# A change to a kernel

A Trainium2 kernel in Tile. Each change is traced through the code before it is run; then its result is given, and at the end why.

## The inputs

From the reference program:

~~~python
kernel_name = 'mk_cond_resid_d2_seqx_r2_36115d'
_drawn_inputs = setup_inputs
def setup_inputs(seed: int=0):
    np.random.seed(seed)
    _w = jnp.asarray
    def _rec_inputs():
        import jax
        import jax.numpy as jnp
        _rk = jax.random.key(seed)
        x = -7.109e-05 + 0.9999 * jax.random.normal(jax.random.fold_in(_rk, 1), (32, 128, 1024), jnp.float32)
        _lenS = 128 - jax.random.randint(jax.random.fold_in(_rk, 7), (32,), 0, max(1, 128 // 4) + 1, jnp.int32)
        _lenS2 = 128 - jax.random.randint(jax.random.fold_in(_rk, 8), (32,), 0, max(1, 128 // 4) + 1, jnp.int32)
        itok_B_1_198 = jax.random.randint(jax.random.fold_in(_rk, 11), (32,), 1, 199, jnp.int32)
        cond_1 = jax.random.uniform(jax.random.fold_in(_rk, 12), (32, 1), jnp.float32, 0.0, 1.37214)
        return (x, itok_B_1_198, cond_1)
    x, itok_B_1_198, cond_1 = _rec_inputs()
    def _L0_cond_setup():
        import jax, jax.numpy as jnp
        import numpy as np
        B, C, T = (128, 128, 1024)
        S, D = (200, 128)
        key = jax.random.key(seed)
        k1, k2, k3 = jax.random.split(key, 3)
        x = jax.random.normal(k1, (B, C, T), dtype=jnp.float32)
        conditions = jax.random.randint(k2, (B,), 0, S, dtype=jnp.int64)
        weights = jax.random.normal(k3, (S, C, D), dtype=jnp.float32) / jnp.sqrt(jnp.float32(C))
        return {'x': x, 'conditions': conditions, 'weights': weights}
    _L0_cond_all = _L0_cond_setup()
    _L0_cond_in = {k: v for k, v in _L0_cond_all.items() if k in ('weights',)}
    del _L0_cond_all
    def _L1_cond_setup():
        import jax, jax.numpy as jnp
        import numpy as np
        B, S, D_MODEL, NHEAD = (4, 1024, 1024, 16)
        HEAD_DIM = D_MODEL // NHEAD
        key = jax.random.key(seed)
        ks = jax.random.split(key, 6)
        scale = 1.0 / np.sqrt(D_MODEL)
        return {'hidden_states': jax.random.normal(ks[0], (B, S, D_MODEL), dtype=jnp.float32), 'attention_precision': jax.random.uniform(ks[1], (B, 1, 1), dtype=jnp.float32, minval=0.5, maxval=2.0), 'Wq': jax.random.normal(ks[2], (D_MODEL, D_MODEL), dtype=jnp.float32) * scale, 'Wk': jax.random.normal(ks[3], (D_MODEL, D_MODEL), dtype=jnp.float32) * scale, 'Wv': jax.random.normal(ks[4], (D_MODEL, D_MODEL), dtype=jnp.float32) * scale, 'Wo': jax.random.normal(ks[5], (D_MODEL, D_MODEL), dtype=jnp.float32) * scale}
    _L1_cond_all = _L1_cond_setup()
    _L1_cond_in = {k: v for k, v in _L1_cond_all.items() if k in ('Wq', 'Wk', 'Wv', 'Wo')}
    del _L1_cond_all
    return {'x': x, 'itok_B_1_198': itok_B_1_198, 'cond_1': cond_1, 'L0_cond_weights': _L0_cond_in['weights'], 'L1_cond_Wq': _L1_cond_in['Wq'], 'L1_cond_Wk': _L1_cond_in['Wk'], 'L1_cond_Wv': _L1_cond_in['Wv'], 'L1_cond_Wo': _L1_cond_in['Wo']}
def setup_inputs(seed=0):
    import zlib
    import numpy as np
    out = dict(_drawn_inputs(seed))
    spreads = {}
    factors = {}
    for name, (base, spread) in spreads.items():
        noise = np.random.default_rng([zlib.crc32(name.encode()), seed]).standard_normal(out[name].shape)
        drawn = base * np.exp(spread * noise) if base else spread * noise
        out[name] = jnp.asarray(drawn.astype(out[name].dtype))
    for name, factor in factors.items():
        out[name] = (out[name] * factor).astype(out[name].dtype)
    return out
~~~

## The kernel

This version passes the check below.

~~~python
from contextlib import ExitStack
import numpy as np
import concourse.bass as bass
import concourse.tile as tile
from concourse import bass_isa, mybir
from concourse.bass import ds
from concourse.masks import make_causal_mask, make_identity
from concourse._compat import with_exitstack
F32 = mybir.dt.float32
F16 = mybir.dt.float16
I32 = mybir.dt.int32
U32 = mybir.dt.uint32
AF = mybir.ActivationFunctionType
ALU = mybir.AluOpType
AX = mybir.AxisListType
PSUM = bass.MemoryType.PSUM
P = 128
B = 32
D = 1024
NB = D // P
NH = 16
CB = 2
CT = CB * P
NCH = B // CB
S_TABLE = 200
NEG = -3.0e38
PROJ = 2.0 ** -25
PSC = 2.0 ** 14
@with_exitstack
def cond_attention(ctx: ExitStack, tc: tile.TileContext, x, tok, cond, wtab, wq, wk, wv, wo, out):
    nc = tc.nc
    pe, act, dve, pool, sp = nc.tensor, nc.scalar, nc.vector, nc.gpsimd, nc.sync
    def mkpool(name, bufs, space=None):
        kw = {"space": space} if space is not None else {}
        return ctx.enter_context(tc.tile_pool(name=name, bufs=bufs, **kw))
    const = mkpool("const", 1)
    small = mkpool("small", 4)
    wpool = mkpool("weights", 1)
    xpool = mkpool("xraw", 2)
    gpool = mkpool("gath", 2)
    x1pool = mkpool("x1", 2)
    xhpool = mkpool("x1h", 2)
    qkpool = mkpool("qk", 2)
    vpool = mkpool("v", 6)
    opool = mkpool("o", 1)
    spool = mkpool("s", 3)
    tpool = mkpool("pt", 2)
    ocpool = mkpool("oc", 1)
    outpool = mkpool("outs", 2)
    ps_p = mkpool("ps_p", 2, PSUM)
    ps_l = mkpool("ps_l", 1, PSUM)
    ps_s = mkpool("ps_s", 2, PSUM)
    ps_t = mkpool("ps_t", 2, PSUM)
    ps_o = mkpool("ps_o", 1, PSUM)
    ident = const.tile([P, P], F32, name="ident")
    make_identity(nc, ident)
    mask = const.tile([P, P], F32, name="mask")
    make_causal_mask(nc, mask, mask_val=NEG)
    toks = const.tile([1, B], I32, name="toks")
    sp.dma_start(toks, tok)
    beta = const.tile([P, B], F32, name="beta")
    sp.dma_start(beta, cond.to_broadcast([P, B]))
    regs = {n: wpool.tile([P, NB, 2, D], F16, name=f"w_{n}") for n in "qkvo"}
    def f32view(t, d):
        return t[:, d].rearrange("p a b -> p (a b)").bitcast(F32)
    def pow2(mx, name, keep):
        pl = const if keep else small
        allm = small.tile([P, 1], F32, name=f"allm_{name}", tag="allm")
        pool.partition_all_reduce(allm, mx, P, bass_isa.ReduceOp.max)
        g = small.tile([P, 1], F32, name=f"gm_{name}", tag="gm")
        dve.tensor_scalar(g, allm, 2.0 ** -100, None, ALU.max)
        p2 = small.tile([P, 1], F32, name=f"p2_{name}", tag="p2")
        dve.tensor_scalar(p2.bitcast(I32), g.bitcast(I32), 0x7F800000, None, ALU.bitwise_and)
        inv = pl.tile([P, 1], F32, name=f"inv_{name}", tag=f"inv_{name}" if keep else "inv")
        dve.tensor_scalar(inv, p2, 2.0 ** -14, None, ALU.mult)
        sc = pl.tile([P, 1], F32, name=f"sc_{name}", tag=f"sc_{name}" if keep else "sc")
        dve.reciprocal(sc, inv)
        return sc, inv
    def load_weight(n, src, stage):
        for d in range(NB):
            sp.dma_start(f32view(stage, d), src[:, d, :])
    def prep_weight(n, stage):
        dst = regs[n]
        mx = small.tile([P, NB], F32, name=f"wmx_{n}", tag="wmx")
        for d in range(NB):
            dve.tensor_reduce(mx[:, d : d + 1], f32view(stage, d), AX.X, ALU.max, apply_absolute_value=True)
        m1 = small.tile([P, 1], F32, name=f"wm1_{n}", tag="wm1")
        dve.tensor_reduce(m1, mx, AX.X, ALU.max)
        sc, inv = pow2(m1, f"w{n}", True)
        for d in range(NB):
            src = f32view(stage, d)
            if stage is dst:
                hi = tpool.tile([P, D], F16, name=f"whi_{n}{d}", tag="pt")
                lo = tpool.tile([P, D], F16, name=f"wlo_{n}{d}", tag="pt")
            else:
                hi, lo = dst[:, d, 0, :], dst[:, d, 1, :]
            act.activation(hi, src, AF.Copy, scale=sc)
            dve.scalar_tensor_tensor(lo, src, sc, hi, ALU.mult, ALU.subtract)
            if stage is dst:
                pool.tensor_copy(dst[:, d, 0, :], hi)
                pool.tensor_copy(dst[:, d, 1, :], lo)
        return inv
    chunks = [dict() for _ in range(NCH)]
    def l0_load(i):
        c = chunks[i]
        c["x"], c["w"] = [], []
        for j in range(CB):
            b = i * CB + j
            xr = xpool.tile([P, D], F32, name=f"x_{b}", tag="x")
            sp.dma_start(xr, x[b])
            idx = sp.value_load(toks[0:1, b : b + 1], min_val=0, max_val=S_TABLE - 1)
            wr = gpool.tile([P, P], F32, name=f"wr_{b}", tag="wr")
            sp.dma_start(wr, wtab[ds(idx, 1)].rearrange("o c d -> (o c) d"))
            wi = gpool.tile([P, P], F32, name=f"wi_{b}", tag="wi")
            pool.tensor_tensor(wi, wr, ident, ALU.add)
            c["x"].append(xr)
            c["w"].append(wi)
        c["x1"] = x1pool.tile([P, NB, CT], F32, name=f"x1_{i}", tag="x1")
    def l0_block(i, t):
        c = chunks[i]
        ps = ps_l.tile([P, CT], F32, name=f"psl_{i}_{t}", tag="psl")
        for j in range(CB):
            pe.matmul(ps[:, j * P : (j + 1) * P], c["x"][j][:, t * P : (t + 1) * P], c["w"][j], start=True, stop=True)
        act.copy(c["x1"][:, t, :], ps)
    def l0_split(i):
        c = chunks[i]
        x1 = c["x1"].rearrange("p a b -> p (a b)")
        mx = small.tile([P, 1], F32, name=f"xmx_{i}", tag="xmx")
        dve.tensor_reduce(mx, x1, AX.X, ALU.max, apply_absolute_value=True)
        sc, inv = pow2(mx, f"x{i}", False)
        c["inv"] = inv
        xh = xhpool.tile([P, 2, NB, CT], F16, name=f"xh_{i}", tag="xh")
        act.activation(xh[:, 0].rearrange("p a b -> p (a b)"), x1, AF.Copy, scale=sc)
        dve.scalar_tensor_tensor(
            xh[:, 1].rearrange("p a b -> p (a b)"), x1, sc, xh[:, 0].rearrange("p a b -> p (a b)"), ALU.mult, ALU.subtract
        )
        c["xh"] = xh
        f = small.tile([P, CB], F32, name=f"f_{i}", tag="f")
        dve.tensor_scalar(f, fb[:, i * CB : (i + 1) * CB], inv, inv, ALU.mult, ALU.mult)
        g = small.tile([P, 1], F32, name=f"g_{i}", tag="g")
        dve.tensor_scalar(g, gb, inv, None, ALU.mult)
        c["f"], c["g"] = f, g
    PASSES = ((0, 0), (0, 1), (1, 0))
    def v_slot(i, j, half):
        c = chunks[i]
        ps = ps_p.tile([P, 512], F32, name=f"psv_{i}_{j}_{half}", tag="psp")
        n = 0
        for d in range(NB):
            for a, w in PASSES:
                pe.matmul(
                    ps, c["xh"][:, a, d, j * P : (j + 1) * P], regs["v"][:, d, w, half * 512 : half * 512 + 512],
                    start=n == 0, stop=n == 3 * NB - 1,
                )
                n += 1
        v = vpool.tile([P, 8, 2, 64], F16, name=f"v_{i}_{j}_{half}", tag="v")
        psv = ps.rearrange("p (h e) -> p h e", e=64)
        act.activation(v[:, :, 0, :], psv, AF.Copy, scale=PROJ)
        dve.scalar_tensor_tensor(v[:, :, 1, :], psv, PROJ, v[:, :, 0, :], ALU.mult, ALU.subtract)
        c.setdefault("v", {})[(j, half)] = v
    def qk_alloc(i, g):
        c = chunks[i]
        c[("q", g)] = qkpool.tile([P, 4, CT], F16, name=f"q_{i}_{g}", tag="q")
        c[("kh", g)] = qkpool.tile([P, 4, CT], F16, name=f"kh_{i}_{g}", tag="kh")
        c[("kl", g)] = qkpool.tile([P, 4, CT], F16, name=f"kl_{i}_{g}", tag="kl")
    def qk_slot(i, e, n_):
        c = chunks[i]
        g, j = divmod(e, 2)
        ps = ps_p.tile([P, CT], F32, name=f"ps{n_}_{i}_{e}", tag="psp")
        n = 0
        for d in range(NB):
            for w, a in PASSES:
                pe.matmul(ps, regs[n_][:, d, w, e * P : (e + 1) * P], c["xh"][:, a, d, :], start=n == 0, stop=n == 3 * NB - 1)
                n += 1
        for s in range(2):
            here, other = slice(64 * s, 64 * s + 64), slice(64 - 64 * s, 128 - 64 * s)
            h = 2 * j + s
            if n_ == "q":
                q = c[("q", g)]
                act.activation(q[here, h, :], ps[here, :], AF.Copy, scale=PROJ)
                dve.scalar_tensor_tensor(q[other, h, :], ps[here, :], PROJ, q[here, h, :], ALU.mult, ALU.subtract)
            else:
                kh, kl = c[("kh", g)], c[("kl", g)]
                act.activation(kh[here, h, :], ps[here, :], AF.Copy, scale=PROJ)
                dve.scalar_tensor_tensor(kl[here, h, :], ps[here, :], PROJ, kh[here, h, :], ALU.mult, ALU.subtract)
                dve.tensor_copy(kh[other, h, :], kh[here, h, :])
                dve.tensor_copy(kl[other, h, :], kl[here, h, :])
    def out_slot(i, eo):
        c = chunks[i]
        ps = ps_p.tile([P, CT], F32, name=f"pso_{i}_{eo}", tag="psp")
        n = 0
        for d in range(NB):
            for w, a in PASSES:
                pe.matmul(ps, regs["o"][:, d, w, eo * P : (eo + 1) * P], c["o"][:, a, d, :], start=n == 0, stop=n == 3 * NB - 1)
                n += 1
        if eo % 2 == 0:
            c["os"] = outpool.tile([P, 2, CT], F32, name=f"os_{i}_{eo}", tag="os")
        dve.scalar_tensor_tensor(c["os"][:, eo % 2, :], ps, c["g"], c["x1"][:, eo, :], ALU.mult, ALU.add)
        if eo % 2 == 1:
            sp.dma_start(out[i, :, eo - 1 : eo + 1, :], c["os"])
    def att_s(u):
        i, g, j = u["id"]
        c = chunks[i]
        ps = ps_s.tile([P, 4, P], F32, name=f"pss_{i}_{g}_{j}", tag="pss")
        cols = slice(j * P, (j + 1) * P)
        for h in range(4):
            for n, k in enumerate(("kh", "kl")):
                pe.matmul(ps[:, h, :], c[("q", g)][:, h, cols], c[(k, g)][:, h, cols], start=n == 0, stop=n == 1)
        s = spool.tile([P, 4, P], F32, name=f"s_{i}_{g}_{j}", tag="s")
        dve.scalar_tensor_tensor(s, ps, c["f"][:, j : j + 1], mask.unsqueeze(1).to_broadcast([P, 4, P]), ALU.mult, ALU.add)
        nm = small.tile([P, 4], F32, name=f"nm_{i}_{g}_{j}", tag="nm")
        dve.tensor_reduce(nm, s, AX.X, ALU.max, negate=True)
        sm = small.tile([P, 4], F32, name=f"sm_{i}_{g}_{j}", tag="sm")
        for h in range(4):
            act.activation(s[:, h, :], s[:, h, :], AF.Exp, bias=nm[:, h : h + 1], accum_out=sm[:, h : h + 1])
        r = small.tile([P, 4], F32, name=f"r_{i}_{g}_{j}", tag="r")
        dve.reciprocal(r, sm)
        pool.tensor_tensor(s, s, r.unsqueeze(2).to_broadcast([P, 4, P]), ALU.mult)
        u["s"] = s
    def att_t(u):
        i, g, j = u["id"]
        ps = ps_t.tile([P, 4, P], F32, name=f"pst_{i}_{g}_{j}", tag="pst")
        for h in range(4):
            pe.transpose(ps[:, h, :], u["s"][:, h, :], ident)
        pt = tpool.tile([P, 2, 4, P], F16, name=f"pt_{i}_{g}_{j}", tag="pt")
        act.activation(pt[:, 0], ps, AF.Copy, scale=PSC)
        dve.scalar_tensor_tensor(pt[:, 1], ps, PSC, pt[:, 0], ALU.mult, ALU.subtract)
        u["pt"] = pt
    def att_o(u):
        i, g, j = u["id"]
        c = chunks[i]
        if "o" not in c:
            c["o"] = opool.tile([P, 2, NB, CT], F16, name=f"o_{i}", tag="o")
        v = c["v"][(j, g // 2)]
        ps = ps_o.tile([P, 4, P], F32, name=f"psa_{i}_{g}_{j}", tag="psa")
        for h in range(4):
            vh = v[:, (g % 2) * 4 + h].rearrange("p a e -> p (a e)")
            for n in range(2):
                pe.matmul(ps[:, h, :], vh, u["pt"][:, n, h, :], start=n == 0, stop=n == 1)
        lo = ocpool.tile([64, 4, P], F32, name=f"ol_{i}_{g}_{j}", tag="ol")
        act.activation(lo, ps[64:128], AF.Copy, scale=1.0 / PSC)
        of = lo
        dve.scalar_tensor_tensor(of, ps[0:64], 1.0 / PSC, lo, ALU.mult, ALU.add)
        oh = ocpool.tile([64, 4, P], F16, name=f"oh_{i}_{g}_{j}", tag="oh")
        act.copy(oh, of)
        cols = slice(j * P, (j + 1) * P)
        for s in range(2):
            here = slice(64 * s, 64 * s + 64)
            es = slice(2 * g, 2 * g + 2)
            o = c["o"]
            dve.tensor_tensor(o[here, 1, es, cols], of[:, s::2, :], oh[:, s::2, :], ALU.subtract)
            dve.tensor_copy(o[here, 0, es, cols], oh[:, s::2, :])
    with tc.manual_schedule(engines={mybir.EngineType.PE}):
        l0_load(0)
        load_weight("v", wv, regs["o"])
        l0_load(1)
        load_weight("q", wq, regs["k"])
        for t in range(NB):
            l0_block(0, t)
        iv = prep_weight("v", regs["o"])
        load_weight("k", wk, regs["o"])
        iq = prep_weight("q", regs["k"])
        ik = prep_weight("k", regs["o"])
        load_weight("o", wo, regs["o"])
        fb = const.tile([P, B], F32, name="fb")
        dve.tensor_scalar(fb, beta, 4.0, 2.0 ** 47, ALU.min, ALU.mult)
        dve.tensor_scalar(fb, fb, iq, ik, ALU.mult, ALU.mult)
        io = prep_weight("o", regs["o"])
        gb = const.tile([P, 1], F32, name="gb")
        dve.tensor_scalar(gb, iv, io, 2.0 ** 25, ALU.mult, ALU.mult)
        l0_split(0)
        slot = 0
        pending = []
        def tick():
            nonlocal slot
            slot += 1
            done = 0
            while pending and pending[0][0] <= slot and done < 2:
                _, fn, u, rest = pending.pop(0)
                fn(u)
                done += 1
                if rest:
                    gap, nfn = rest[0]
                    item = [slot + gap, nfn, u, rest[1:]]
                    k = 0
                    while k < len(pending) and pending[k][0] <= item[0]:
                        k += 1
                    pending.insert(k, item)
        def add_unit(i, g, j, at):
            pending.append([slot + at, att_s, {"id": (i, g, j)}, [(3, att_t), (2, att_o)]])
            pending.sort(key=lambda a: a[0])
        l0_todo = []
        def l0_tick():
            if l0_todo:
                l0_todo.pop(0)()
        def queue_l0(i):
            if i < NCH:
                l0_todo.append(lambda: l0_load(i))
                for t in range(NB):
                    l0_todo.append(lambda t=t: l0_block(i, t))
                l0_todo.append(lambda: l0_split(i))
        l0_todo += [lambda t=t: l0_block(1, t) for t in range(NB)] + [lambda: l0_split(1)]
        for i in range(NCH + 1):
            if i < NCH:
                for half in range(2):
                    for j in range(CB):
                        v_slot(i, j, half)
                        tick()
                        tick()
            if i > 0:
                if i == NCH:
                    while pending:
                        tick()
                for eo in range(NB):
                    out_slot(i - 1, eo)
                    tick()
                chunks[i - 1].clear()
                if i < NCH:
                    queue_l0(i + 1)
            if i < NCH:
                for g in range(4):
                    qk_alloc(i, g)
                    for e in (2 * g, 2 * g + 1):
                        for n_ in "qk":
                            qk_slot(i, e, n_)
                            l0_tick()
                            tick()
                    for j in range(CB):
                        add_unit(i, g, j, 1 + 2 * j)
def kernel(x, itok_B_1_198, cond_1, L0_cond_weights, L1_cond_Wq, L1_cond_Wk, L1_cond_Wv, L1_cond_Wo):
    import concourse.bacc as _bacc
    from concourse.bass_utils import run_bass_kernel_spmd as _run
    def wt(w):
        return np.ascontiguousarray(np.asarray(w).T.reshape(NB, P, D).transpose(1, 0, 2))
    arrays = {
        "in_x": np.ascontiguousarray(x),
        "in_tok": np.ascontiguousarray(itok_B_1_198).reshape(1, B),
        "in_cond": np.ascontiguousarray(cond_1).reshape(1, B),
        "in_wtab": np.ascontiguousarray(L0_cond_weights),
        "in_wq": wt(L1_cond_Wq),
        "in_wk": wt(L1_cond_Wk),
        "in_wv": wt(L1_cond_Wv),
        "in_wo": wt(L1_cond_Wo),
    }
    nc = _bacc.Bacc("TRN2", target_bir_lowering=False, num_devices=1, dynamic_dma_scratch_size=1024)
    args = [nc.dram_tensor(n, a.shape, mybir.dt.from_np(a.dtype), kind="ExternalInput").ap() for n, a in arrays.items()]
    out = nc.dram_tensor("out_dram", (NCH, P, NB, CT), F32, kind="ExternalOutput").ap()
    with tile.TileContext(nc) as tc:
        cond_attention(tc, *args, out)
    r = _run(nc, [arrays], core_ids=[0])
    got = r.results[0]["out_dram"]
    got = got.reshape(NCH, P, NB, CB, P).transpose(0, 3, 4, 2, 1)
    return np.ascontiguousarray(got).reshape(B, P, D)
~~~

## The check

Each version is built for the chip and then run in the instruction-level simulator with its race detector on. The run must end, and the outputs must be finite and agree with the reference within bounds. A version can fail by a data race, a semaphore race, a deadlock, NaN or inf, wrong values, a read of memory that it has not written, or a refusal by the build. The simulator fills memory that was never written with NaN and refuses most reads of bytes that still belong to an earlier tile. Tile gives a tile its slot at its first write; tiles of one tag take their slots in the order in which the code first writes them, while other ready work may be reordered; a deadlock over slots is found when the kernel is built.

## Change 1, to the kernel above

~~~diff
--- before.py
+++ after.py
@@ -38,19 +38,18 @@
     wpool = mkpool("weights", 1)
     xpool = mkpool("xraw", 2)
     gpool = mkpool("gath", 2)
-    x1pool = mkpool("x1", 2)
     xhpool = mkpool("x1h", 2)
-    qkpool = mkpool("qk", 2)
+    qkpool = mkpool("qk", 3)
     vpool = mkpool("v", 6)
     opool = mkpool("o", 1)
-    spool = mkpool("s", 3)
-    tpool = mkpool("pt", 2)
+    spool = mkpool("s", 2)
+    ppool = mkpool("p", 2)
+    tpool = mkpool("pt", 3)
     ocpool = mkpool("oc", 1)
     outpool = mkpool("outs", 2)
-    ps_p = mkpool("ps_p", 2, PSUM)
+    ps_p = mkpool("ps_p", 4, PSUM)
     ps_l = mkpool("ps_l", 1, PSUM)
     ps_s = mkpool("ps_s", 2, PSUM)
-    ps_t = mkpool("ps_t", 2, PSUM)
     ps_o = mkpool("ps_o", 1, PSUM)
     ident = const.tile([P, P], F32, name="ident")
     make_identity(nc, ident)
@@ -61,12 +60,17 @@
     beta = const.tile([P, B], F32, name="beta")
     sp.dma_start(beta, cond.to_broadcast([P, B]))
     regs = {n: wpool.tile([P, NB, 2, D], F16, name=f"w_{n}") for n in "qkvo"}
+    x1buf = [const.tile([P, NB, CT], F32, name=f"x1_{k}") for k in range(2)]
     def f32view(t, d):
         return t[:, d].rearrange("p a b -> p (a b)").bitcast(F32)
-    def pow2(mx, name, keep):
+    def bound_all(mx, name):
+        m1 = small.tile([P, 1], F32, name=f"m1_{name}", tag="m1")
+        dve.tensor_reduce(m1, mx, AX.X, ALU.max)
+        allm = small.tile([P, 1], F32, name=f"allm_{name}", tag="allm")
+        pool.partition_all_reduce(allm, m1, P, bass_isa.ReduceOp.max)
+        return allm
+    def pow2(allm, name, keep):
         pl = const if keep else small
-        allm = small.tile([P, 1], F32, name=f"allm_{name}", tag="allm")
-        pool.partition_all_reduce(allm, mx, P, bass_isa.ReduceOp.max)
         g = small.tile([P, 1], F32, name=f"gm_{name}", tag="gm")
         dve.tensor_scalar(g, allm, 2.0 ** -100, None, ALU.max)
         p2 = small.tile([P, 1], F32, name=f"p2_{name}", tag="p2")
@@ -76,32 +80,29 @@
         sc = pl.tile([P, 1], F32, name=f"sc_{name}", tag=f"sc_{name}" if keep else "sc")
         dve.reciprocal(sc, inv)
         return sc, inv
-    def load_weight(n, src, stage):
-        for d in range(NB):
-            sp.dma_start(f32view(stage, d), src[:, d, :])
-    def prep_weight(n, stage):
-        dst = regs[n]
-        mx = small.tile([P, NB], F32, name=f"wmx_{n}", tag="wmx")
-        for d in range(NB):
-            dve.tensor_reduce(mx[:, d : d + 1], f32view(stage, d), AX.X, ALU.max, apply_absolute_value=True)
-        m1 = small.tile([P, 1], F32, name=f"wm1_{n}", tag="wm1")
-        dve.tensor_reduce(m1, mx, AX.X, ALU.max)
-        sc, inv = pow2(m1, f"w{n}", True)
-        for d in range(NB):
-            src = f32view(stage, d)
-            if stage is dst:
-                hi = tpool.tile([P, D], F16, name=f"whi_{n}{d}", tag="pt")
-                lo = tpool.tile([P, D], F16, name=f"wlo_{n}{d}", tag="pt")
-            else:
-                hi, lo = dst[:, d, 0, :], dst[:, d, 1, :]
-            act.activation(hi, src, AF.Copy, scale=sc)
-            dve.scalar_tensor_tensor(lo, src, sc, hi, ALU.mult, ALU.subtract)
-            if stage is dst:
-                pool.tensor_copy(dst[:, d, 0, :], hi)
-                pool.tensor_copy(dst[:, d, 1, :], lo)
-        return inv
+    def load_weight(src, stage, d):
+        sp.dma_start(f32view(stage, d), src[:, d, :])
+    wmx = {n: const.tile([P, NB], F32, name=f"wmx_{n}") for n in "qkvo"}
+    def weight_max(n, stage, d):
+        dve.tensor_reduce(wmx[n][:, d : d + 1], f32view(stage, d), AX.X, ALU.max, apply_absolute_value=True)
+    def weight_sum(n, stage, d):
+        j = outpool.tile([P, D], F16, name=f"junk_{n}{d}", tag="os")
+        act.activation(j, f32view(stage, d), AF.Abs, accum_out=wmx[n][:, d : d + 1])
+    def split_weight(n, stage, sc, d):
+        src = f32view(stage, d)
+        hi, lo = regs[n][:, d, 0, :], regs[n][:, d, 1, :]
+        act.activation(hi, src, AF.Copy, scale=sc)
+        dve.scalar_tensor_tensor(lo, src, sc, hi, ALU.mult, ALU.subtract)
+    def split_in_place(n, sc, d):
+        src = f32view(regs[n], d)
+        t = xpool.tile([P, 2, D], F16, name=f"wt_{n}{d}", tag="x")
+        act.activation(t[:, 0], src, AF.Copy, scale=sc)
+        dve.scalar_tensor_tensor(t[:, 1], src, sc, t[:, 0], ALU.mult, ALU.subtract)
+        return lambda: dve.tensor_copy(regs[n][:, d], t)
     chunks = [dict() for _ in range(NCH)]
     def l0_load(i):
+        if i >= NCH:
+            return
         c = chunks[i]
         c["x"], c["w"] = [], []
         for j in range(CB):
@@ -111,35 +112,36 @@
             idx = sp.value_load(toks[0:1, b : b + 1], min_val=0, max_val=S_TABLE - 1)
             wr = gpool.tile([P, P], F32, name=f"wr_{b}", tag="wr")
             sp.dma_start(wr, wtab[ds(idx, 1)].rearrange("o c d -> (o c) d"))
-            wi = gpool.tile([P, P], F32, name=f"wi_{b}", tag="wi")
-            pool.tensor_tensor(wi, wr, ident, ALU.add)
             c["x"].append(xr)
-            c["w"].append(wi)
-        c["x1"] = x1pool.tile([P, NB, CT], F32, name=f"x1_{i}", tag="x1")
-    def l0_block(i, t):
-        c = chunks[i]
-        ps = ps_l.tile([P, CT], F32, name=f"psl_{i}_{t}", tag="psl")
+            c["w"].append(wr)
+    def l0_identity(i):
+        for w in chunks[i]["w"]:
+            pool.tensor_tensor(w, w, ident, ALU.add)
+    def l0_mm(i, t):
+        c = chunks[i]
+        ps = c[("psl", t)] = ps_l.tile([P, CT], F32, name=f"psl_{i}_{t}", tag="psl")
         for j in range(CB):
             pe.matmul(ps[:, j * P : (j + 1) * P], c["x"][j][:, t * P : (t + 1) * P], c["w"][j], start=True, stop=True)
-        act.copy(c["x1"][:, t, :], ps)
-    def l0_split(i):
-        c = chunks[i]
-        x1 = c["x1"].rearrange("p a b -> p (a b)")
-        mx = small.tile([P, 1], F32, name=f"xmx_{i}", tag="xmx")
-        dve.tensor_reduce(mx, x1, AX.X, ALU.max, apply_absolute_value=True)
-        sc, inv = pow2(mx, f"x{i}", False)
-        c["inv"] = inv
-        xh = xhpool.tile([P, 2, NB, CT], F16, name=f"xh_{i}", tag="xh")
-        act.activation(xh[:, 0].rearrange("p a b -> p (a b)"), x1, AF.Copy, scale=sc)
-        dve.scalar_tensor_tensor(
-            xh[:, 1].rearrange("p a b -> p (a b)"), x1, sc, xh[:, 0].rearrange("p a b -> p (a b)"), ALU.mult, ALU.subtract
-        )
-        c["xh"] = xh
-        f = small.tile([P, CB], F32, name=f"f_{i}", tag="f")
-        dve.tensor_scalar(f, fb[:, i * CB : (i + 1) * CB], inv, inv, ALU.mult, ALU.mult)
-        g = small.tile([P, 1], F32, name=f"g_{i}", tag="g")
-        dve.tensor_scalar(g, gb, inv, None, ALU.mult)
-        c["f"], c["g"] = f, g
+    def l0_copy(i, t):
+        c = chunks[i]
+        act.copy(x1buf[i % 2][:, t, :], c.pop(("psl", t)))
+    def l0_max(i, t):
+        c = chunks[i]
+        if t == 0:
+            c["xmx"] = small.tile([P, NB], F32, name=f"xmx_{i}", tag="xmx")
+        dve.tensor_reduce(c["xmx"][:, t : t + 1], x1buf[i % 2][:, t, :], AX.X, ALU.max, apply_absolute_value=True)
+    def l0_bound(i):
+        c = chunks[i]
+        c["allm"] = bound_all(c["xmx"], f"x{i}")
+    def l0_split(i, k, n=4):
+        c = chunks[i]
+        if k == 0:
+            c["sc"], c["inv"] = pow2(c["allm"], f"x{i}", False)
+            c["xh"] = xhpool.tile([P, 2, NB, CT], F16, name=f"xh_{i}", tag="xh")
+        w = slice(k * NB // n, (k + 1) * NB // n)
+        hi, lo, x1 = (t[:, w, :].rearrange("p a b -> p (a b)") for t in (c["xh"][:, 0], c["xh"][:, 1], x1buf[i % 2]))
+        act.activation(hi, x1, AF.Copy, scale=c["sc"])
+        dve.scalar_tensor_tensor(lo, x1, c["sc"], hi, ALU.mult, ALU.subtract)
     PASSES = ((0, 0), (0, 1), (1, 0))
     def v_slot(i, j, half):
         c = chunks[i]
@@ -152,180 +154,266 @@
                     start=n == 0, stop=n == 3 * NB - 1,
                 )
                 n += 1
+            if d == NB // 2 - 1:
+                tick()
         v = vpool.tile([P, 8, 2, 64], F16, name=f"v_{i}_{j}_{half}", tag="v")
         psv = ps.rearrange("p (h e) -> p h e", e=64)
         act.activation(v[:, :, 0, :], psv, AF.Copy, scale=PROJ)
         dve.scalar_tensor_tensor(v[:, :, 1, :], psv, PROJ, v[:, :, 0, :], ALU.mult, ALU.subtract)
         c.setdefault("v", {})[(j, half)] = v
-    def qk_alloc(i, g):
-        c = chunks[i]
-        c[("q", g)] = qkpool.tile([P, 4, CT], F16, name=f"q_{i}_{g}", tag="q")
-        c[("kh", g)] = qkpool.tile([P, 4, CT], F16, name=f"kh_{i}_{g}", tag="kh")
-        c[("kl", g)] = qkpool.tile([P, 4, CT], F16, name=f"kl_{i}_{g}", tag="kl")
+        tick()
     def qk_slot(i, e, n_):
         c = chunks[i]
-        g, j = divmod(e, 2)
         ps = ps_p.tile([P, CT], F32, name=f"ps{n_}_{i}_{e}", tag="psp")
         n = 0
         for d in range(NB):
             for w, a in PASSES:
                 pe.matmul(ps, regs[n_][:, d, w, e * P : (e + 1) * P], c["xh"][:, a, d, :], start=n == 0, stop=n == 3 * NB - 1)
                 n += 1
-        for s in range(2):
-            here, other = slice(64 * s, 64 * s + 64), slice(64 - 64 * s, 128 - 64 * s)
-            h = 2 * j + s
+        while len(units) - done[0] >= 3:
+            tick()
+        if n_ == "q":
+            t = c[("q", e)] = qkpool.tile([P, 2, CT], F16, name=f"q_{i}_{e}", tag="q")
+        else:
+            t = c[("k", e)] = qkpool.tile([P, 2, 2, CT], F16, name=f"k_{i}_{e}", tag="k")
+        halves = [(s, slice(64 * s, 64 * s + 64), slice(64 - 64 * s, 128 - 64 * s)) for s in range(2)]
+        for s, here, _ in halves:
+            act.activation(t[here, s, :] if n_ == "q" else t[here, 0, s, :], ps[here, :], AF.Copy, scale=PROJ)
+        for s, here, other in halves:
             if n_ == "q":
-                q = c[("q", g)]
-                act.activation(q[here, h, :], ps[here, :], AF.Copy, scale=PROJ)
-                dve.scalar_tensor_tensor(q[other, h, :], ps[here, :], PROJ, q[here, h, :], ALU.mult, ALU.subtract)
+                dve.scalar_tensor_tensor(t[other, s, :], ps[here, :], PROJ, t[here, s, :], ALU.mult, ALU.subtract)
             else:
-                kh, kl = c[("kh", g)], c[("kl", g)]
-                act.activation(kh[here, h, :], ps[here, :], AF.Copy, scale=PROJ)
-                dve.scalar_tensor_tensor(kl[here, h, :], ps[here, :], PROJ, kh[here, h, :], ALU.mult, ALU.subtract)
-                dve.tensor_copy(kh[other, h, :], kh[here, h, :])
-                dve.tensor_copy(kl[other, h, :], kl[here, h, :])
-    def out_slot(i, eo):
-        c = chunks[i]
-        ps = ps_p.tile([P, CT], F32, name=f"pso_{i}_{eo}", tag="psp")
-        n = 0
-        for d in range(NB):
-            for w, a in PASSES:
-                pe.matmul(ps, regs["o"][:, d, w, eo * P : (eo + 1) * P], c["o"][:, a, d, :], start=n == 0, stop=n == 3 * NB - 1)
-                n += 1
+                dve.scalar_tensor_tensor(t[here, 1, s, :], ps[here, :], PROJ, t[here, 0, s, :], ALU.mult, ALU.subtract)
+        if n_ == "k":
+            for s, here, other in halves:
+                dve.tensor_copy(t[other, :, s, :], t[here, :, s, :])
+        if n_ == "k":
+            att(i, e)
+        tick()
+    def out_mm(i, ps, eo, d0, d1):
+        c = chunks[i]
+        for d in range(d0, d1):
+            for k, (w, a) in enumerate(PASSES):
+                pe.matmul(
+                    ps, regs["o"][:, d, w, eo * P : (eo + 1) * P], c["o"][:, a, d, :],
+                    start=d == 0 and k == 0, stop=d == NB - 1 and k == 2,
+                )
+    def out_end(i, ps, eo):
+        c = chunks[i]
+        if eo == 0:
+            c["g"] = small.tile([P, 1], F32, name=f"g_{i}", tag="g")
+            dve.tensor_scalar(c["g"], gb, c["inv"], None, ALU.mult)
         if eo % 2 == 0:
             c["os"] = outpool.tile([P, 2, CT], F32, name=f"os_{i}_{eo}", tag="os")
-        dve.scalar_tensor_tensor(c["os"][:, eo % 2, :], ps, c["g"], c["x1"][:, eo, :], ALU.mult, ALU.add)
+        dve.scalar_tensor_tensor(c["os"][:, eo % 2, :], ps, c["g"], x1buf[i % 2][:, eo, :], ALU.mult, ALU.add)
         if eo % 2 == 1:
             sp.dma_start(out[i, :, eo - 1 : eo + 1, :], c["os"])
-    def att_s(u):
-        i, g, j = u["id"]
-        c = chunks[i]
-        ps = ps_s.tile([P, 4, P], F32, name=f"pss_{i}_{g}_{j}", tag="pss")
-        cols = slice(j * P, (j + 1) * P)
+    def out_slot(i, eo):
+        ps = ps_p.tile([P, CT], F32, name=f"pso_{i}_{eo}", tag="psp")
+        out_mm(i, ps, eo, 0, NB)
+        out_end(i, ps, eo)
+        outs[0] += eo == NB - 1
+        tick()
+    def att_scores(c, i, e):
+        ps = ps_s.tile([P, 2, CB, P], F32, name=f"pss_{i}_{e}", tag="pss")
+        q, k = c.pop(("q", e)), c.pop(("k", e))
+        for s in range(2):
+            for j in range(CB):
+                cols = slice(j * P, (j + 1) * P)
+                for a in range(2):
+                    pe.matmul(ps[:, s, j, :], q[:, s, cols], k[:, a, s, cols], start=a == 0, stop=a == 1)
+        if "f" not in c:
+            c["f"] = small.tile([P, CB], F32, name=f"f_{i}", tag="f")
+            dve.tensor_scalar(c["f"], fb[:, i * CB : (i + 1) * CB], c["inv"], c["inv"], ALU.mult, ALU.mult)
+        s = spool.tile([P, 2, CB, P], F32, name=f"s_{i}_{e}", tag="s")
+        for j in range(CB):
+            dve.scalar_tensor_tensor(
+                s[:, :, j, :], ps[:, :, j, :], c["f"][:, j : j + 1], mask.unsqueeze(1).to_broadcast([P, 2, P]), ALU.mult, ALU.add
+            )
+        sf = s.rearrange("p s j k -> p (s j) k")
+        nm = small.tile([P, 4], F32, name=f"nm_{i}_{e}", tag="nm")
+        dve.tensor_reduce(nm, sf, AX.X, ALU.max, negate=True)
+        c[("s", e)] = sf, nm
+    def att_exp(c, i, e):
+        sf, nm = c[("s", e)]
+        sm = small.tile([P, 4], F32, name=f"sm_{i}_{e}", tag="sm")
         for h in range(4):
-            for n, k in enumerate(("kh", "kl")):
-                pe.matmul(ps[:, h, :], c[("q", g)][:, h, cols], c[(k, g)][:, h, cols], start=n == 0, stop=n == 1)
-        s = spool.tile([P, 4, P], F32, name=f"s_{i}_{g}_{j}", tag="s")
-        dve.scalar_tensor_tensor(s, ps, c["f"][:, j : j + 1], mask.unsqueeze(1).to_broadcast([P, 4, P]), ALU.mult, ALU.add)
-        nm = small.tile([P, 4], F32, name=f"nm_{i}_{g}_{j}", tag="nm")
-        dve.tensor_reduce(nm, s, AX.X, ALU.max, negate=True)
-        sm = small.tile([P, 4], F32, name=f"sm_{i}_{g}_{j}", tag="sm")
-        for h in range(4):
-            act.activation(s[:, h, :], s[:, h, :], AF.Exp, bias=nm[:, h : h + 1], accum_out=sm[:, h : h + 1])
-        r = small.tile([P, 4], F32, name=f"r_{i}_{g}_{j}", tag="r")
+            act.activation(sf[:, h, :], sf[:, h, :], AF.Exp, bias=nm[:, h : h + 1], accum_out=sm[:, h : h + 1])
+        c[("s", e)] = sf, sm
+    def att_norm(c, i, e):
+        sf, sm = c[("s", e)]
+        r = small.tile([P, 4], F32, name=f"r_{i}_{e}", tag="r")
         dve.reciprocal(r, sm)
-        pool.tensor_tensor(s, s, r.unsqueeze(2).to_broadcast([P, 4, P]), ALU.mult)
-        u["s"] = s
-    def att_t(u):
-        i, g, j = u["id"]
-        ps = ps_t.tile([P, 4, P], F32, name=f"pst_{i}_{g}_{j}", tag="pst")
-        for h in range(4):
-            pe.transpose(ps[:, h, :], u["s"][:, h, :], ident)
-        pt = tpool.tile([P, 2, 4, P], F16, name=f"pt_{i}_{g}_{j}", tag="pt")
-        act.activation(pt[:, 0], ps, AF.Copy, scale=PSC)
-        dve.scalar_tensor_tensor(pt[:, 1], ps, PSC, pt[:, 0], ALU.mult, ALU.subtract)
-        u["pt"] = pt
-    def att_o(u):
-        i, g, j = u["id"]
-        c = chunks[i]
+        pool.tensor_tensor(sf, sf, r.unsqueeze(2).to_broadcast([P, 4, P]), ALU.mult)
+    def att_high(c, i, e):
+        sf, _ = c[("s", e)]
+        p = c[("p", e)] = ppool.tile([P, 2, 4, P], F16, name=f"p_{i}_{e}", tag="p")
+        act.activation(p[:, 0], sf, AF.Copy, scale=PSC)
+    def att_turn(c, i, e):
+        (sf, _), p = c.pop(("s", e)), c.pop(("p", e))
+        dve.scalar_tensor_tensor(p[:, 1], sf, PSC, p[:, 0], ALU.mult, ALU.subtract)
+        pt = c[("pt", e)] = tpool.tile([P, 8, P], F16, name=f"pt_{i}_{e}", tag="pt")
+        sp.dma_start_transpose(pt, p.rearrange("p a h k -> p (a h k)"))
+    def att_values(c, i, e):
+        pt = c.pop(("pt", e))
+        ps = ps_o.tile([P, 2, CB, P], F32, name=f"psa_{i}_{e}", tag="psa")
+        for s in range(2):
+            for j in range(CB):
+                v = c["v"][(j, e // 4)][:, (2 * e + s) % 8].rearrange("p a e -> p (a e)")
+                for a in range(2):
+                    pe.matmul(ps[:, s, j, :], v, pt[:, 4 * a + 2 * s + j, :], start=a == 0, stop=a == 1)
+        lo = ocpool.tile([64, 2, CT], F32, name=f"ol_{i}_{e}", tag="ol")
+        psf = ps.rearrange("p s j q -> p s (j q)")
+        act.activation(lo, psf[64:128], AF.Copy, scale=1.0 / PSC)
+        c[("of", e)] = psf, lo
+    def att_sum(c, i, e):
+        psf, lo = c[("of", e)]
+        of = c[("of", e)] = ocpool.tile([P, CT], F32, name=f"of_{i}_{e}", tag="of")
+        for s in range(2):
+            dve.scalar_tensor_tensor(of[64 * s : 64 * s + 64], psf[0:64, s], 1.0 / PSC, lo[:, s], ALU.mult, ALU.add)
+    def att_out(c, i, e):
         if "o" not in c:
             c["o"] = opool.tile([P, 2, NB, CT], F16, name=f"o_{i}", tag="o")
-        v = c["v"][(j, g // 2)]
-        ps = ps_o.tile([P, 4, P], F32, name=f"psa_{i}_{g}_{j}", tag="psa")
-        for h in range(4):
-            vh = v[:, (g % 2) * 4 + h].rearrange("p a e -> p (a e)")
-            for n in range(2):
-                pe.matmul(ps[:, h, :], vh, u["pt"][:, n, h, :], start=n == 0, stop=n == 1)
-        lo = ocpool.tile([64, 4, P], F32, name=f"ol_{i}_{g}_{j}", tag="ol")
-        act.activation(lo, ps[64:128], AF.Copy, scale=1.0 / PSC)
-        of = lo
-        dve.scalar_tensor_tensor(of, ps[0:64], 1.0 / PSC, lo, ALU.mult, ALU.add)
-        oh = ocpool.tile([64, 4, P], F16, name=f"oh_{i}_{g}_{j}", tag="oh")
-        act.copy(oh, of)
-        cols = slice(j * P, (j + 1) * P)
-        for s in range(2):
-            here = slice(64 * s, 64 * s + 64)
-            es = slice(2 * g, 2 * g + 2)
-            o = c["o"]
-            dve.tensor_tensor(o[here, 1, es, cols], of[:, s::2, :], oh[:, s::2, :], ALU.subtract)
-            dve.tensor_copy(o[here, 0, es, cols], oh[:, s::2, :])
-    with tc.manual_schedule(engines={mybir.EngineType.PE}):
+        o, of = c["o"], c[("of", e)]
+        act.copy(o[:, 0, e, :], of)
+    def att_low(c, i, e):
+        o, of = c["o"], c.pop(("of", e))
+        dve.tensor_tensor(o[:, 1, e, :], of, o[:, 0, e, :], ALU.subtract)
+    now = 0
+    queue = {}
+    def at(slots, fn):
+        queue.setdefault(now + slots, []).append(fn)
+    def tick():
+        nonlocal now
+        now += 1
+        for fn in queue.pop(now, ()):
+            fn()
+        att_tick()
+    STEPS = (att_scores, att_exp, att_norm, att_high, att_turn, att_values, att_sum, att_out, att_low)
+    WAIT = (2, 1, 1, 1, 1, 2, 1, 1, 1)
+    HOLD = {0: (4, 2), 3: (4, 2), 4: (5, 3), 5: (6, 1), 6: (8, 1)}
+    units, done = [], [0] * len(STEPS)
+    since, outs = {}, [0]
+    def att(i, e):
+        units.append((i, e))
+        since[(i, e)] = now + 1
+    def att_tick():
+        for k in reversed(range(len(STEPS))):
+            n = done[k]
+            if n >= (len(units) if k == 0 else done[k - 1]):
+                continue
+            i, e = units[n]
+            if now < since[(i, e)] + WAIT[k] or (k in HOLD and n - done[HOLD[k][0]] >= HOLD[k][1]) or (k == 7 and outs[0] < i):
+                continue
+            STEPS[k](chunks[i], i, e)
+            since[(i, e)] = now
+            done[k] += 1
+    AHEAD = 4
+    def queue_l0(i, first):
+        if i >= NCH:
+            return
+        at(first, lambda: l0_identity(i))
+        for t in range(NB):
+            at(first + t, lambda t=t: l0_mm(i, t))
+            at(first + t, lambda t=t: l0_copy(i, t))
+            at(first + t + 1, lambda t=t: l0_max(i, t))
+        at(first + NB, lambda: l0_load(i + 1))
+        at(first + NB + 2, lambda: l0_bound(i))
+        for k in range(4):
+            at(first + NB + 3 + k, lambda k=k: l0_split(i, k))
+    with tc.manual_schedule():
         l0_load(0)
-        load_weight("v", wv, regs["o"])
+        for d in range(NB):
+            load_weight(wv, regs["o"], d)
+        l0_identity(0)
+        for t in range(NB):
+            l0_mm(0, t)
+            l0_copy(0, t)
+            l0_max(0, t)
+            weight_max("v", regs["o"], t)
         l0_load(1)
-        load_weight("q", wq, regs["k"])
-        for t in range(NB):
-            l0_block(0, t)
-        iv = prep_weight("v", regs["o"])
-        load_weight("k", wk, regs["o"])
-        iq = prep_weight("q", regs["k"])
-        ik = prep_weight("k", regs["o"])
-        load_weight("o", wo, regs["o"])
+        for d in range(NB):
+            load_weight(wq, regs["k"], d)
+        l0_bound(0)
+        bv = bound_all(wmx["v"], "wv")
+        for k in range(4):
+            l0_split(0, k)
+        sv, iv = pow2(bv, "wv", True)
+        l0_identity(1)
+        for d in range(NB):
+            split_weight("v", regs["o"], sv, d)
+            load_weight(wk, regs["o"], d)
+            l0_mm(1, d)
+            l0_copy(1, d)
+            l0_max(1, d)
+        l0_bound(1)
+        for d in range(NB):
+            weight_sum("q", regs["k"], d)
+        for k in range(4):
+            l0_split(1, k)
+        bq = bound_all(wmx["q"], "wq")
+        for n, (half, j) in enumerate(((0, 0), (0, 1), (1, 0), (1, 1))):
+            v_slot(0, j, half)
+            if n == 0:
+                sq, iq = pow2(bq, "wq", True)
+                for d in range(NB):
+                    split_weight("q", regs["k"], sq, d)
+                    weight_max("k", regs["o"], d)
+        bk = bound_all(wmx["k"], "wk")
+        sk, ik = pow2(bk, "wk", True)
+        for d in range(NB):
+            split_weight("k", regs["o"], sk, d)
+            load_weight(wo, regs["o"], d)
+        for j in range(CB):
+            v_slot(1, j, 0)
         fb = const.tile([P, B], F32, name="fb")
         dve.tensor_scalar(fb, beta, 4.0, 2.0 ** 47, ALU.min, ALU.mult)
         dve.tensor_scalar(fb, fb, iq, ik, ALU.mult, ALU.mult)
-        io = prep_weight("o", regs["o"])
         gb = const.tile([P, 1], F32, name="gb")
-        dve.tensor_scalar(gb, iv, io, 2.0 ** 25, ALU.mult, ALU.mult)
-        l0_split(0)
-        slot = 0
-        pending = []
-        def tick():
-            nonlocal slot
-            slot += 1
-            done = 0
-            while pending and pending[0][0] <= slot and done < 2:
-                _, fn, u, rest = pending.pop(0)
-                fn(u)
-                done += 1
-                if rest:
-                    gap, nfn = rest[0]
-                    item = [slot + gap, nfn, u, rest[1:]]
-                    k = 0
-                    while k < len(pending) and pending[k][0] <= item[0]:
-                        k += 1
-                    pending.insert(k, item)
-        def add_unit(i, g, j, at):
-            pending.append([slot + at, att_s, {"id": (i, g, j)}, [(3, att_t), (2, att_o)]])
-            pending.sort(key=lambda a: a[0])
-        l0_todo = []
-        def l0_tick():
-            if l0_todo:
-                l0_todo.pop(0)()
-        def queue_l0(i):
-            if i < NCH:
-                l0_todo.append(lambda: l0_load(i))
-                for t in range(NB):
-                    l0_todo.append(lambda t=t: l0_block(i, t))
-                l0_todo.append(lambda: l0_split(i))
-        l0_todo += [lambda t=t: l0_block(1, t) for t in range(NB)] + [lambda: l0_split(1)]
-        for i in range(NCH + 1):
-            if i < NCH:
-                for half in range(2):
+        ws = {}
+        def wo_bound():
+            ws["b"] = bound_all(wmx["o"], "wo")
+        def wo_scale():
+            ws["s"], io = pow2(ws["b"], "wo", True)
+            dve.tensor_scalar(gb, iv, io, 2.0 ** 25, ALU.mult, ALU.mult)
+        def wo_split(d):
+            at(1, split_in_place("o", ws["s"], d))
+        for d in range(NB):
+            at(6 + d // 2, lambda d=d: (weight_sum if d % 2 else weight_max)("o", regs["o"], d))
+            at(11 + d, lambda d=d: wo_split(d))
+        at(10, wo_bound)
+        at(11, wo_scale)
+        queue[now + 11].insert(0, queue[now + 11].pop())
+        at(20, lambda: l0_load(2))
+        for i in range(NCH):
+            if i > 0:
+                for half in range(1 if i == 1 else 0, 2):
                     for j in range(CB):
                         v_slot(i, j, half)
+            order = [(e, n_) for e in range(NB) for n_ in "qk"]
+            if i == 0:
+                order.sort(key=lambda x: 2 * x[0] + (2.5 if x[1] == "k" else 0))
+            for n, (e, n_) in enumerate(order):
+                if i > 0 and n == AHEAD:
+                    while done[-1] < i * NB:
                         tick()
-                        tick()
-            if i > 0:
-                if i == NCH:
-                    while pending:
-                        tick()
-                for eo in range(NB):
-                    out_slot(i - 1, eo)
-                    tick()
-                chunks[i - 1].clear()
-                if i < NCH:
-                    queue_l0(i + 1)
-            if i < NCH:
-                for g in range(4):
-                    qk_alloc(i, g)
-                    for e in (2 * g, 2 * g + 1):
-                        for n_ in "qk":
-                            qk_slot(i, e, n_)
-                            l0_tick()
-                            tick()
-                    for j in range(CB):
-                        add_unit(i, g, j, 1 + 2 * j)
+                    queue_l0(i + 1, 2)
+                    for eo in range(NB):
+                        out_slot(i - 1, eo)
+                    chunks[i - 1].clear()
+                qk_slot(i, e, n_)
+        early = [(ps_p, "psp")] * 4 + [(ps_l, "psl"), (ps_s, "pss")]
+        pso = [pl.tile([P, CT], F32, name=f"pse_{k}", tag=tag) for k, (pl, tag) in enumerate(early)]
+        for d0, d1 in ((0, NB - 4), (NB - 4, NB - 2), (NB - 2, NB - 1), (NB - 1, NB)):
+            while done[-1] < i * NB + d1:
+                tick()
+            for eo, ps in enumerate(pso):
+                out_mm(i, ps, eo, d0, d1)
+                if d1 == NB:
+                    out_end(i, ps, eo)
+                tick()
+        for eo in range(len(pso), NB):
+            out_slot(i, eo)
 def kernel(x, itok_B_1_198, cond_1, L0_cond_weights, L1_cond_Wq, L1_cond_Wk, L1_cond_Wv, L1_cond_Wo):
     import concourse.bacc as _bacc
     from concourse.bass_utils import run_bass_kernel_spmd as _run
~~~

### Trace

1. The hunks, in order.
   - Pools: `x1pool` and `ps_t` go. `qk` becomes 3, `s` 2, `pt` 3, `ps_p` 4, and `ppool` (2) is new.
   - `x1buf`: two fixed const tiles replace the rotating x1.
   - `bound_all` and `pow2`: the cross-partition maximum is split from the scale.
   - Weights: per-`d` load, `weight_max` or `weight_sum`, `split_weight`, and `split_in_place` through tag "x".
   - Layer 0: in-place `l0_identity`, separate mm, copy, max, bound and split in four parts.
   - `v_slot`, `qk_slot`: ticks inside; q and k tiles per `e`; `att` queued.
   - Output: `out_mm`/`out_end`, `outs` counter.
   - Attention: nine steps with `WAIT` and `HOLD`; a DMA transpose replaces the PE transpose.
   - Driver: `manual_schedule()` without an engine list, new prologue, and a tail with six early PSUM tiles.

2. PSUM: `ps_p` 4, `ps_l` 1, `ps_s` 2 and `ps_o` 1 make 8 banks. The largest tile is 512 fp32, one bank. It fits exactly.

3. SBUF, bytes per partition, small tiles taken as 32.
   - Before: weights 131072, const 1696, x 8192, wr+wi 2048, x1 16384, xh 16384, qk 12288, v 12288, o 8192, s 6144, pt 4096, oc 3072, os 4096, small 13·128 = 1664. Total 227616.
   - After: weights 131072, const 1824 plus x1buf 16384, x 8192, wr 1024, xh 16384, q 3072, k 6144, v 12288, o 8192, s 4096, p 4096, pt 6144, oc 2048+1024, os 4096, small 12·128 = 1536. Total 227616.
   - Both totals are equal. The limit is 229376 less the scratch of 1024, so space closes.

4. Staging of weights. wv lies in `regs["o"]`, is split to `regs["v"]`, and `load_weight(wk, regs["o"], d)` follows split `d`. wq lies in `regs["k"]` and is split to `regs["q"]` inside `n == 0`; only later does `split_weight("k", ...)` write `regs["k"]`. wo follows the split of k, block by block. Every overwrite stands after the reads, and Tile orders such pairs.

5. Is `weight_sum` a valid bound? A sum of absolute values is at least the maximum, so nothing overflows fp16. For q the row sum is near 26, against a maximum near 0.15, so q shrinks by about 2^7, to about 0.1. Its low half then has an absolute error near 2^-25, about 2^-22 relative. `iq` undoes the power of two in `fb`, and `io` does so in `gb`. For o the even blocks use max and the odd ones sum; the overall maximum still bounds all. The junk tile is 2048 bytes, as "os" is, and the accumulator column is fp32.

6. Order of `wo`. Maxima come at ticks 6 to 9, `wo_bound` at 10, and at 11 `queue[now + 11].insert(0, queue[now + 11].pop())` puts `wo_scale` before `wo_split(0)`. `wo_split(d)` runs at 11+d and its copy at 12+d, listed after `wo_split(d+1)`. Two "x" slots therefore hold `d` and `d+1`; `d+2` comes at 13+d, after copy `d`. The last copy is at 19 and `l0_load(2)` at 20, so x_4 and x_5 find their slots released. Tick 20 is reached: 16 qk slots plus two v slots of two ticks.

7. Layer 0 in steady state. `queue_l0(i + 1, 2)` places copy `t` at tick 2+t. `out_slot(i - 1, eo)` ends with tick eo+1. Could the copy overwrite `x1buf` before the residual reads it? Copy 0 runs in the tick of `out_slot` 1, after read 0; copy 7 runs at tick 9, after all eight. Closed. mm precedes copy in each tick's list, so the single psl slot cycles. Split ends at tick 16, and 8 out ticks plus 12 qk ticks precede the next `v_slot`. The loads of i+2 stand at tick 10, after mm 7 at tick 9.

8. q/k slots. For i > 0 `while len(units) - done[0] >= 3` leaves at most two earlier units, plus the new one: 3. For i = 0 the sort gives q0, q1, k0, q2, k1, q3, so q is one ahead. Could four q tiles live? With k0 attached at T, unit 0 scores at T+3, the tick ending k1. q2 is allocated at T+1 with q0 and q1 live: 3. q3 comes at T+3 with q1 and q2 live: 3. Unit n scores at T+3+2n, as turn n−2 frees its hold in the same tick (`reversed` runs turn first). The count stays at 3.

9. Pipeline holds. s: scores n needs turn n−2 emitted, 2 slots. p: the same. pt: turn needs values n−3 done, 3 slots. ol and psa: values n needs sum n−1. of: sum n needs low n−1. o: `k == 7 and outs[0] < i` holds `att_out` until the last `out_slot` of the previous chunk. Each reused slot has its last read earlier in program order, so no forward slot wait arises.

10. Do the Python loops end? `while done[-1] < i * NB` needs only chunk i−1, whose `outs` condition was met a chunk earlier. Chunk i has only two units by then (`AHEAD = 4`). Both loops progress.

11. v slots, 6. Chunk 0 takes four and chunk 1 half 0 two. Chunk 1 half 1 reuses chunk 0 half 0, read by units 0 to 3. Values 3 is emitted at T+15, the last tick of chunk 0's qk loop, before that `v_slot`. Later chunks reuse half 0 of the previous one only at their own half 1, four ticks later. Closed.

12. Attention layout. `p` has free index a·512 + (2s+j)·128 + k, so transposed block 4a+2s+j matches `pt[:, 4 * a + 2 * s + j, :]`. The dtype is 2-byte, the source 128 partitions by 1024, the destination SBUF and the issuer SP; the Trainium skill's DMA page allows the transpose only in this form from SP or ACT. All transposes share the SP stream, so the two-stream corruption it warns of does not apply. The exact 3-D output handling of `dma_start_transpose` is not printed. q carries high on `here` and low on `other`, and k is copied to both halves, so the 128-row product gives the full sum. `of[64s:64s+64]` puts heads 2e and 2e+1 in block e, as the weights expect.

13. Ticks in the middle of `v_slot` and the tail interleave matmuls of other tiles. The Trainium skill's PSUM page makes a starting matmul clear the bits of its whole bank on the quadrants it writes, so a bank shared by interleaved open groups on the same quadrants would be a fault. Each tile owns its bank here, and groups inside scores or values banks are sequential. Closed.

14. Tail. pse_0 to 3 take the four psp slots, pse_4 psl and pse_5 one pss. Remaining scores have the other pss slot, and its reads stand in the same step. `out_mm` with d0 to d1 reads only blocks with `done[-1]` reached. `start` is at d 0 and `stop` at d 7. `out_end` frees banks before `out_slot` 6 and 7.

15. First reads: all eight columns of `wmx` and `xmx` are written before the reduction; `fb` precedes the first score; `gb` is written at tick 11, before the first `out_end`; `inv` rotates over 4, one per chunk.

16. Forecast: no fault was reached. The riskiest new access is the transposed `pt` read, closed by the block index match, with the builder's acceptance of that call as the remaining uncertainty. Next is the fixed `x1buf`, closed by the tick offsets of step 7. The version is expected to pass.

Verdict before the run: it passes the check (chance of passing: 83 in 100).

### Result

The version passed the check.

## Why change 1 passed

A near version was refused by the build:

~~~text
ValueError: I-1074: Engine Pool is invalid for TensorScalarPtr instruction. Must be DVE. A scalar_tensor_tensor runs only on the Vector engine (DVE), and the compiler refuses the program. Use nc.vector.scalar_tensor_tensor
  line 290, in tick: fn()
  line 383, in <lambda>: at(11 + d, lambda d=d: wo_split(d))
  line 380, in wo_split: at(1, split_in_place("o", ws["s"], d))
  line 100, in split_in_place: pool.scalar_tensor_tensor(t[:, 1], src, sc, t[:, 0], ALU.mult, ALU.subtract)
~~~

From that version to this one:

~~~diff
--- before.py
+++ after.py
@@ -89,14 +89,14 @@
         j = outpool.tile([P, D], F16, name=f"junk_{n}{d}", tag="os")
         act.activation(j, f32view(stage, d), AF.Abs, accum_out=wmx[n][:, d : d + 1])
-    def split_weight(n, stage, sc, d, eng=None):
+    def split_weight(n, stage, sc, d):
         src = f32view(stage, d)
         hi, lo = regs[n][:, d, 0, :], regs[n][:, d, 1, :]
         act.activation(hi, src, AF.Copy, scale=sc)
-        (eng or dve).scalar_tensor_tensor(lo, src, sc, hi, ALU.mult, ALU.subtract)
+        dve.scalar_tensor_tensor(lo, src, sc, hi, ALU.mult, ALU.subtract)
     def split_in_place(n, sc, d):
         src = f32view(regs[n], d)
         t = xpool.tile([P, 2, D], F16, name=f"wt_{n}{d}", tag="x")
         act.activation(t[:, 0], src, AF.Copy, scale=sc)
-        pool.scalar_tensor_tensor(t[:, 1], src, sc, t[:, 0], ALU.mult, ALU.subtract)
+        dve.scalar_tensor_tensor(t[:, 1], src, sc, t[:, 0], ALU.mult, ALU.subtract)
         return lambda: dve.tensor_copy(regs[n][:, d], t)
     chunks = [dict() for _ in range(NCH)]
~~~

The line that could most easily have broken is the low half in `split_in_place`: `dve.scalar_tensor_tensor(t[:, 1], src, sc, t[:, 0], ALU.mult, ALU.subtract)`. The near version issued the same call from `pool`, and the build stopped there: "Engine Pool is invalid for TensorScalarPtr instruction. Must be DVE". The call chain in the message, `tick`, then `wo_split`, then `split_in_place`, is the deferred split of wo, so the message names the line itself. The deciding rule, that this operation runs only on the Vector engine, comes from the message. In the kernel before the change, `prep_weight` made the low half with `dve` and used `pool` only for `tensor_copy`.

The near diff also drops `eng=None` from `split_weight`. Its default already chose `dve`, and the message does not name that line.

One tight ordering, which no `HOLD` entry guards, is the v slot reused by `v_slot(1, 0, 1)`. Units 0 to 3 of chunk 0 read that slot. Values of unit 3 are emitted by the tick at `d == NB // 2 - 1`, and `v = vpool.tile(...)` stands after that tick, so the last read precedes the overwrite in program order. A version without that tick was not run.

On a chip. No chip run of this version is shown, and a pass in the simulator leaves that open.

The trace in hindsight. The forecast was right. Steps 6 to 11 decided the ordering risks, but no step asked whether the engine of the call in `split_in_place` is allowed.

Step 11 is false in "T+15, the last tick of chunk 0's qk loop": k0 is the third slot and ends at T+1, so the sixteenth ends at T+14. T+15 is the tick inside `v_slot(1, 0, 1)`, still before the v tile is written.

Step 14 is false in "Remaining scores have the other pss slot": scores of unit 7 are emitted one tick before low of unit 3, so none remain when the early tiles are first written.

Step 12 left the handling of `dma_start_transpose` open; the pass settles that the build accepts it and the values agree in the simulator.

To carry over. When an elementwise call is moved between Vector and Pool to balance load, check that the exact operation exists on the new engine: `scalar_tensor_tensor` is refused on Pool, while `tensor_copy` and `tensor_tensor` are used there in these kernels.
